# A change to a kernel

A Trainium2 kernel in raw Bass. Each change is traced through the code before it is run; then its result is given, and at the end why.

## The inputs

From the reference program:

~~~python
kernel_name = 'mk_xattn_ffn_d1_seqx_r8_2c07eb'
~~~

The reference program's inputs, by name, type and shape:

~~~text
x: float32 [16, 56, 256]
ctx_512: float32 [16, 1500, 64]
L0_xattn_Wq: float32 [256, 256]
L0_xattn_Wkv_expand: float32 [512, 64]
L0_xattn_Wout: float32 [256, 256]
L0_ffn_w_gate: float32 [1024, 256]
L0_ffn_w_up: float32 [1024, 256]
L0_ffn_w_down: float32 [256, 1024]
~~~

## The kernel

This version passes the check below. Parts that the changes do not touch are left out, as marked.

~~~python
from contextlib import ExitStack
from concourse import mybir
F32, BF16, F16 = mybir.dt.float32, mybir.dt.bfloat16, mybir.dt.float16
ALU = mybir.AluOpType
ACT = mybir.ActivationFunctionType
AX_X = mybir.AxisListType.X
P = 128
EPS = 1e-5
NEG = -3.0e38
MAGIC = 1.5 * 2.0 ** 23
CODED = MAGIC + 0x4600
NT_SLOT0 = 8
GU0 = NT_SLOT0
# ... lines 14 to 42 stand in the diff
           ('gpsimd', 'gpsimd'), ('vector', 'vector')]
FINISHER = ['gpsimd', 'gpsimd', 'gpsimd', 'gpsimd', 'gpsimd', 'vector', 'vector']
def xattn_ffn(nc, x, ctx_512, wq, wkv, wout, w_gate, w_up, w_down, out):
    B, S, C = x.shape
    L = ctx_512.shape[2]
    I = w_gate.shape[0]
    HD = 16
    R = 3
    NB = 4
    NH = C // HD
    T = B * S
    NT = T // P
    HALVES = C // P
    NP = B // 2
    PJ = NP // 2
    Q = 64
    RH = Q // HD
    HV = HD + 1
    CT = 2 * 2 * S
    KT = PJ * 2 * S
# ... lines 63 to 67 left out
    WN = I * C
    WF = WN // P
    PIECE = 1024
    NPIECE = WF // PIECE
    SCALE = float(HD) ** -0.5
    assert T % P == 0 and S <= Q and HALVES == 2 and NG == 2 and KT <= 512 and NT == 7 and L == Q and NP == GU0
# ... lines 74 to 82 stand in the diff
    for t in range(NT):
# ... lines 84 to 96 stand in the diff
    with ExitStack() as ctx:
        def sb(name, shape, dt=F32):
            return ctx.enter_context(nc.sbuf_tensor(name, shape, dt))
        def sem(name):
            return ctx.enter_context(nc.semaphore(name))
        x_sb = sb("x_sb", [P, NT, C])
        ctx_sb = sb("ctx_sb", [2 * S, PJ, 2, L])
        wq_sb = sb("wq_sb", [P, HALVES, C])
        wkv_in_sb = sb("wkv_in_sb", [P, 4, L])
        wkv_sb = sb("wkv_sb", [P, 4, 2, L])
        wo_sb = sb("wo_sb", [P, HALVES, C])
        wf_sb = sb("wf_sb", [P, 3, WF])
        xn_sb = sb("xn_sb", [P, 4, C])
        xnT = sb("xnT", [P, HALVES, T])
        wqT = sb("wqT", [P, HALVES, C])
        woT = sb("woT", [P, HALVES, C])
        wkvT = sb("wkvT", [P, 2 * C])
        ctxT = sb("ctxT", [P, KT + Q - S])
        kT = sb("kT", [P, 2, HALVES, KT])
        k_wide = sb("k_wide", [P, 2, HALVES, RH, KT])
        qT = sb("qT", [P, HALVES, B, Q])
# ... lines 118 to 130 left out
        minus_half = sb("minus_half", [P, 2])
        minus_magic = sb("minus_magic", [P, 1])
        table_in, table_out = sb("table_in", [P, 1]), sb("table_out", [P, 1])
        mean_w = sb("mean_w", [P, P])
        stats = sb("stats", [P, 2 * NT, 6])
        mv = sb("mv", [P, 2 * NT, 2])
        veps = sb("veps", [P, 2 * NT])
        negm = sb("negm", [P, 2 * NT])
        rstd = sb("rstd", [P, 2 * NT])
# ... lines 140 to 159 left out
        MI = [ctx.enter_context(nc.psum_tensor(f"bank{i}", [P, 512], F32)) for i in range(NB)]
        x_in = [sem(f"x_in{i}") for i in range(len(X_PARTS))]
        ctx_in = sem("ctx_in")
        ctx2_in = sem("ctx2_in")
        wkv_in, wq_in, wo_in, wkv_ready = sem("wkv_in"), sem("wq_in"), sem("wo_in"), sem("wkv_ready")
        wf_in = [sem(f"wf_in{i}") for i in range(3)]
        wt_in = [sem(f"wt_in{i}") for i in range(3)]
        out_done = sem("out_done")
        const_ready = sem("const_ready")
        pads_ready = sem("pads_ready")
        max_ready, stats_ready = sem("max_ready"), sem("stats_ready")
        y_amax_ready, y_scale_ready = sem("y_amax_ready"), sem("y_scale_ready")
        h_amax_ready, h_scale_ready = sem("h_amax_ready"), sem("h_scale_ready")
# ... lines 173 to 178 stand in the diff
        scores_written, sub_ready = sem("scores_written"), sem("sub_ready")
        exp_ready, rden_ready = sem("exp_ready"), sem("rden_ready")
        veps_ready, negm_ready, rstd_ready = sem("veps_ready"), sem("negm_ready"), sem("rstd_ready")
        y_ready = sem("y_ready")
        yint_ready = sem("yint_ready")
        asum_ready = sem("asum_ready")
        w_inv_ready = sem("w_inv_ready")
        w_int_ready, tern_ready = sem("w_int_ready"), sem("tern_ready")
        gu_written, silu_ready, h_ready = sem("gu_written"), sem("silu_ready"), sem("h_ready")
        gu_scale_ready = sem("gu_scale_ready")
        table_in_ready = sem("table_in_ready")
        warm_ready = sem("warm_ready")
        o_ready = sem("o_ready")
        r_ready = sem("r_ready")
        hint_ready = {(e, c): sem(f"hint_{e}{c}") for e in ("gpsimd", "vector") for c in range(NG)}
# ... lines 194 to 196 left out
        def wait_read(eng, *jobs):
            for bank in range(NB):
                counts = [misc_no[j] // NB + 1 for j in jobs if misc_no[j] % NB == bank]
                if counts:
                    eng.wait_ge(misc_read[bank], max(counts))
        def misc_read_at(job):
            return misc_read[misc_no[job] % NB], misc_no[job] // NB + 1
# ... lines 204 to 207 left out
        CONSTS = ["ident", "minus_half", "head_mask", "sel", "causal", "ident_h"]
        def const(eng, name):
            eng.wait_ge(const_ready, CONSTS.index(name) + 1)
        def x_part(t):
            return next(i for i, (a, b) in enumerate(X_PARTS) if a <= t < b)
        def widen(eng, ops, slot, engine):
            for c, hf, g in WIDENINGS.get((slot, engine), []):
                j0, j1 = KEY_GROUPS[c][g]
# ... lines 216 to 222 stand in the diff
        x_v = x.rearrange("b s c -> (b s) c").rearrange("(t p) c -> p t c", p=P)
        out_v = out.rearrange("b s c -> (b s) c").rearrange("(t p) c -> p t c", p=P)
        def round_h(eng, ops, engine, t, c):
            if ROUNDER[t][c] != engine:
                return
            eng.wait_ge(r_ready, t + 1)
            if t >= 2:
                eng.wait_ge(misc_written, misc_no[("ht", t - 2)] + 1)
            ops.tensor_scalar(h_int[:, t % 2, c, :], h_sb[:, t % 3, GC * c:GC * c + GC], r_tok[:, 1, t:t + 1], CODED,
# ... lines 232 to 238 stand in the diff
            elif kind == "ctx":
                c, par = divmod(i, 2)
# ... lines 241 to 246 stand in the diff
                eng.dma_start(wq_sb[:, :, :], wq.rearrange("(o p) c -> p o c", p=P)).then_inc(wq_in, 16)
            elif kind == "wo":
                eng.dma_start(wo_sb[:, :, :], wout.rearrange("(o p) c -> p o c", p=P)).then_inc(wo_in, 16)
            else:
                w = (w_gate, w_up, w_down)[i]
                eng.dma_start(wf_sb[:, i, :].rearrange("p (a c) -> p a c", c=w.shape[1]),
                              w.rearrange("(a p) c -> p a c", p=P)).then_inc(wf_in[i], 16)
        def read_misc(eng, copy, job):
            n = misc_no[job]
            kind, i = job[0], job[1]
            bank = MI[n % NB]
            eng.wait_ge(misc_written, n + 1)
            if kind == "wkvT":
                last = copy(wkvT[:, :], bank[:, :])
# ... lines 261 to 275 stand in the diff
                    last = copy(v_wide[:, VB * i:VB * i + VB, :, HV * par:HV * par + HD],
                                bank[:, :].rearrange("p (b h d) -> p b h d", b=VB, d=HD),
                                scale=parity_mask[:, par:par + 1])
            elif kind == "mean":
                last = copy(w_scale[:, i:i + 1], bank[:, 0:1], bias=EPS)
            elif kind == "tr":
                if i >= 2:
                    eng.wait_ge(misc_written, misc_no[("pv", i - 2)] + 1)
                n0 = 4 * 2 * S * job[2]
                last = copy(pT[:, i % 2, n0:n0 + 4 * 2 * S].rearrange("p (m b q) -> p m b q", m=4, b=2),
                            bank[:, :].rearrange("p (m b q) -> p m b q", m=4, b=2)[:, :, :, 0:S])
            elif kind == "aT":
                last = copy(attnT[:, :, 2 * S * i:2 * S * i + 2 * S].rearrange("p i (b q) -> p i b q", b=2),
                            bank[:, 0:C].rearrange("p (i b q) -> p i b q", i=HALVES, b=2)[:, :, :, 0:S])
            elif kind == "xqT":
                codes = bank[:, :].bitcast(F16)[:, 0:C].rearrange("p (i o) -> p i o", i=HALVES)
                last = copy(xqT[:, i, :, :], codes, scale=256.0, bias=-1536.0)
            elif kind == "ht":
                if i >= 2:
                    eng.wait_ge(misc_written, misc_no[("dn", i - 2)] + 1)
                last = copy(hT[:, i % 2, :, :], bank[:, :].bitcast(F16).rearrange("p (c q) -> p c q", c=NC8),
                            scale=256.0, bias=-1536.0)
            last.then_inc(misc_read[n % NB], 1)
        def read_misc_jobs(eng, copy, engine, s):
            for job in misc[s]:
                if reader(job) == engine:
                    read_misc(eng, copy, job)
# ... lines 303 to 316 left out
        def _(pool):
# ... lines 318 to 322 left out
            own = sem("pool_chain")
# ... lines 324 to 336 left out
            done(nc.gpsimd.tensor_tensor(head_mask[:, 0:RH], head_mask[:, 0:RH], head_mask[:, RH:2 * RH], ALU.add))
# ... lines 338 to 341 left out
            link(nc.gpsimd.affine_select(out=causal[0:Q, :], in_=causal[0:Q, :], compare_op=ALU.is_ge, fill=NEG,
                                         base=0, pattern=[[-1, S]], channel_multiplier=1))
            done(nc.gpsimd.affine_select(out=causal[Q:, :], in_=causal[Q:, :], compare_op=ALU.is_ge, fill=NEG,
                                         base=0, pattern=[[-1, S]], channel_multiplier=1))
# ... lines 346 to 382 stand in the diff
                if s in OP_AT:
                    moments_to_factors(NT + OP_AT[s])
            def second_rstd(s):
                if s in OP_AT:
                    power(NT + OP_AT[s])
            def second_layer_norm(s):
                if s in OP_AT:
                    t = OP_AT[s]
# ... lines 391 to 393 left out
                    normalise(NT + t, t, y_sb[:, t % 2, :], yn_ready)
            def round_tokens(s):
                if s in AMAX_AT:
                    t = AMAX_AT[s]
                    pool.wait_ge(y_ready, t + 1)
                    if t >= 2:
                        pool.wait_ge(misc_written, misc_no[("xqT", t - 2)] + 1)
                    nc.gpsimd.tensor_scalar(y_int[:, t % 2, :], y_sb[:, t % 2, :], r_tok[:, 0, t:t + 1], CODED,
                                            ALU.mult, ALU.add).then_inc(yint_ready, 1)
            def round_weights(s):
                for i in range(3 * NPIECE):
                    if s == ROUND_SLOTS[i]:
# ... lines 406 to 408 left out
                        nc.gpsimd.tensor_scalar(piece, piece, w_inv[:, w:w + 1], MAGIC, ALU.mult,
                                                ALU.add).then_inc(w_int_ready, 1)
# ... lines 411 to 414 left out
            def add_residual(s):
                t = s - DN0
                if 0 <= t < NT and FINISHER[t] != "vector":
                    wait_read(pool, ("dn", t))
                    nc.gpsimd.tensor_tensor(o_sb[:, t, :], o_sb[:, t, :], x_sb[:, t, :],
                                            ALU.add).then_inc(o_ready, 1)
# ... lines 421 to 437 left out
        def _(act):
            def load_tables(function):
                nc.scalar.activation(table_out[:, :], table_in[:, :], function)
            for name in ACT_LOADS:
                if name == "tables":
                    act.wait_ge(table_in_ready, 1)
                    load_tables(ACT.Exp)
                else:
# ... lines 446 to 452 stand in the diff
                    act.wait_ge(sub_ready, u + 1)
                    nc.scalar.activation(probs[:, u % R, :, 0:S], probs[:, u % R, :, 0:S],
                                         ACT.Exp).then_inc(exp_ready, 1)
# ... lines 456 to 466 stand in the diff
                    read_misc(act, copy, ("tr", u, 0))
                    read_misc(act, copy, ("tr", u, 1))
            def sum_magnitudes(s):
                if s in ABS_SLOTS:
                    w = ABS_SLOTS.index(s)
# ... lines 472 to 474 left out
            def ternary_signs(s):
                for i in range(3 * NPIECE):
                    if s == SIGN_SLOTS[i]:
# ... lines 478 to 482 left out
            def silu_gate(s, c):
                t = s - GU0
                if 0 <= t < NT:
# ... lines 486 to 490 left out
                    nc.scalar.activation(g_sb[:, t % 2, GC * c:GC * c + GC], SC[:, j % 4, :], ACT.Silu,
                                         scale=s_out[:, 0, t:t + 1]).then_inc(silu_ready, 1)
            def read_gated(s):
                if 0 <= s - HT0 < NT:
                    read_misc(act, copy, ("ht", s - HT0))
            def scale_down_product(s):
                t = s - DN0
                if 0 <= t < NT and FINISHER[t] != "vector":
                    n = misc_no[("dn", t)]
                    act.wait_ge(misc_written, n + 1)
                    act.wait_ge(dn_scale_ready, t + 1)
# ... lines 502 to 519 stand in the diff
        @block.vector
        def _(dve):
            def copy(dst, src, scale=None, bias=None):
                if bias is not None:
                    return nc.vector.tensor_scalar(dst, src, 1.0, bias, ALU.mult, ALU.add)
                if scale is not None:
                    return nc.vector.tensor_scalar(dst, src, scale, 1.0, ALU.mult, ALU.mult)
                return nc.vector.tensor_copy(dst, src)
            nc.vector.memset(table_in[:, :], 0.0).then_inc(table_in_ready, 1)
            nc.vector.memset(warm[:, :], 0.0).then_inc(warm_ready, 1)
            for par in range(2):
                for half in range(2):
                    rows = slice(Q * half, Q * half + Q)
# ... lines 533 to 535 left out
            nc.vector.memset(qT[:, :, :, S:], 0.0)
            nc.vector.memset(ctxT[:, KT:], 0.0)
            nc.vector.memset(pT[:, :, NH // 2 * 2 * S:], 1.0)
            nc.vector.memset(probs[:, :, :, S:], 0.0).then_inc(pads_ready, 1)
            def ln1_moments(first, last):
                for t in range(first, last):
                    dve.wait_ge(x_in[x_part(t)], 16)
                    nc.vector.bn_stats(stats[:, t, :], x_sb[:, t, :]).then_inc(stats_ready, 1)
                for t in range(first, last):
                    dve.wait_ge(stats_ready, t + 1)
                    nc.vector.bn_aggr(mv[:, t, :], stats[:, t, :]).then_inc(mv_ready, 1)
# ... lines 547 to 563 stand in the diff
                u = s
                if u < NP:
                    dve.wait_ge(scores_written, u + 1)
                    nc.vector.tensor_reduce(mx[:, u % R, :].rearrange("p (r h) -> p r h", r=2), scores_of(u), axis=AX_X,
                                            op=ALU.max).then_inc(max_ready, 1)
            def subtract_maxima(s):
                u = s
                if u < NP:
                    dve.wait_ge(max_ready, u + 1)
                    if u >= R:
                        dve.wait_ge(misc_written, misc_no[("tr", u - R, 1)] + 1)
                    nc.vector.tensor_tensor(probs[:, u % R, :, 0:S].rearrange("p (r h) k -> p r h k", r=2),
                                            scores_of(u),
# ... lines 577 to 584 stand in the diff
                    dve.wait_ge(misc_written, n + 1)
                    nc.vector.reciprocal(rden[:, u % 2, :, None], sums[:, :, HD:HV]).then_inc(rden_ready, 1)
                    dve.wait_ge(rden_ready, u + 1)
                    if u >= 2:
                        dve.wait_ge(misc_written, misc_no[("aT", u - 2)] + 1)
                    nc.vector.tensor_tensor(attn[:, u % 2, :].rearrange("p (h d) -> p h d", h=NH), sums[:, :, 0:HD],
# ... lines 591 to 599 stand in the diff
                if s in OP_AT:
                    t = OP_AT[s]
                    n = misc_no[("op", t)]
                    dve.wait_ge(misc_written, n + 1)
                    nc.vector.tensor_tensor(x_sb[:, t, :], MI[n % NB][:, 0:C], x_sb[:, t, :],
                                            ALU.add).then_inc(misc_read[n % NB], 1)
            def second_stats(s):
                if s in OP_AT:
                    t = OP_AT[s]
                    wait_read(dve, ("op", t))
                    nc.vector.bn_stats(stats[:, NT + t, :], x_sb[:, t, :]).then_inc(stats_ready, 1)
            def second_moments(s):
                if s in OP_AT:
                    t = OP_AT[s]
                    dve.wait_ge(stats_ready, NT + t + 1)
                    nc.vector.bn_aggr(mv[:, NT + t, :], stats[:, NT + t, :]).then_inc(mv_ready, 1)
# ... lines 616 to 621 left out
            def token_scales(s):
                if s in AMAX_AT:
                    t = AMAX_AT[s]
                    dve.wait_ge(y_amax_ready, t + 1)
                    nc.vector.tensor_scalar(s_tok[:, 0, t:t + 1], amax[:, 0, t:t + 1], 1.0 / 127.0, EPS,
                                            ALU.mult, ALU.add).then_inc(y_scale_ready, 1)
# ... lines 628 to 632 left out
            def gate_up_scales(s):
                if s in AMAX_AT:
# ... lines 635 to 637 left out
                    nc.vector.tensor_tensor(s_out[:, 0:2, t], w_scale[:, 0:2], s_tok[:, 0, t:t + 1].to_broadcast([P, 2]),
                                            ALU.mult).then_inc(gu_scale_ready, 1)
# ... lines 640 to 644 left out
            def gate_times_up(s, c):
                t = s - GU0
                if 0 <= t < NT:
# ... lines 648 to 653 left out
                    nc.vector.scalar_tensor_tensor(h_sb[:, t % 3, cols], SC[:, j % 4, :], s_out[:, 1, t:t + 1],
                                                   g_sb[:, t % 2, cols], ALU.mult, ALU.mult).then_inc(h_ready, 1)
# ... lines 656 to 661 left out
            def gated_scales(s):
                t = s - GU0
                if 0 <= t < NT:
                    dve.wait_ge(h_amax_ready, t + 1)
                    nc.vector.tensor_scalar(s_tok[:, 1, t:t + 1], amax[:, 1, t:t + 1], 1.0 / 127.0, EPS,
                                            ALU.mult, ALU.add).then_inc(h_scale_ready, 1)
            def invert_gated_scales(s):
                t = s - GU0
                if 0 <= t < NT:
# ... lines 671 to 673 left out
                    nc.vector.tensor_tensor(s_out[:, 2, t:t + 1], s_tok[:, 1, t:t + 1], w_scale[:, 2:3],
                                            ALU.mult).then_inc(dn_scale_ready, 1)
# ... lines 676 to 679 left out
            def add_down_product(s):
                t = s - DN0
                if 0 <= t < NT:
                    if FINISHER[t] != "vector":
                        return
                    n = misc_no[("dn", t)]
                    dve.wait_ge(misc_written, n + 1)
                    dve.wait_ge(dn_scale_ready, t + 1)
# ... lines 688 to 694 stand in the diff
                read_misc_banks(s)
                first_moments(s)
                token_scales(s)
                invert_token_scales(s)
                add_attention(s)
                second_stats(s)
                gate_up_scales(s)
                second_moments(s)
# ... lines 703 to 709 stand in the diff
                second_stats(s)
                gate_up_scales(s)
# ... lines 712 to 717 stand in the diff
                gated_scales(s)
                invert_gated_scales(s)
                round_gated(s, 0)
# ... lines 721 to 723 left out
        def _(pe):
            def mm(*a, **k):
                return nc.tensor.matmul(*a, **k)
            def take_bank(job):
                n = misc_no[job]
# ... lines 729 to 731 left out
            def write_values(i):
                jobs = [("v", i), ("v", i + 2)]
                assert misc_no[jobs[1]] == misc_no[jobs[0]] + 1
                wait_read(pe, ("wkvT", 0), ("ctxT", 0))
                pe.wait_ge(pads_ready, 1)
                both = [take_bank(job) for job in jobs]
                wv = wkvT[:, C:2 * C].rearrange("l (h e d) -> l e h d", e=2, d=HD)
                for b in range(VB):
                    c0 = S * (VB * i + b)
                    for half in range(2):
                        rows = slice(Q * half, Q * half + Q)
                        for par in range(2):
                            last = mm(both[half][Q * par:Q * par + Q, P * b:P * b + P], ctxT[rows, c0:c0 + Q],
                                      wv[rows, par, :, :], start=True, stop=True)
                            if b == VB - 1 and par == 1:
                                last.then_inc(misc_written, 1)
            def write_misc(job):
                kind, i = job[0], job[1]
# ... lines 750 to 753 left out
                bank = take_bank(job)
                if kind == "wkvT":
                    const(pe, "ident")
                    pe.wait_ge(wkv_ready, 1)
                    for o in range(4):
                        last = nc.tensor.transpose(bank[:, P * o:P * o + P],
                                                   wkv_sb[:, o, :, :].rearrange("p e l -> p (e l)"), ident[:, :])
                elif kind == "ctxT":
                    pe.wait_ge(ctx_in, 32)
                    pe.wait_ge(ctx2_in, 32)
                    for j in range(PJ):
# ... lines 765 to 774 stand in the diff
                    for a in range(HALVES):
                        for o in range(HALVES):
# ... lines 777 to 793 stand in the diff
                    last = mm(bank[:, 0:1], mean_w[:, :], asum[:, i:i + 1], start=True, stop=True)
                elif kind == "xqT":
                    pe.wait_ge(yint_ready, i + 1)
                    const(pe, "ident_h")
                    codes = y_int[:, i % 2, :].bitcast(F16)
                    for a in range(HALVES):
                        last = nc.tensor.transpose(bank[:, :].bitcast(F16)[:, P * a:P * a + P],
                                                   codes[:, 2 * P * a:2 * P * a + 2 * P:2], ident_h[:, :])
                last.then_inc(misc_written, 1)
            def scores(s):
                u = s
                if u >= NP:
                    return
                c, j = divmod(u, PJ)
                b = 2 * (u % 2)
                if u >= 2:
                    pe.wait_ge(sub_ready, u - 1)
# ... lines 811 to 818 stand in the diff
                for r in range(2):
                    rows = slice(Q * r, Q * r + Q)
                    for par in range(2):
                        out_ = SC[Q * par:Q * par + Q, b + r, 0:2 * CT].rearrange("p (h k) -> p h k", k=S)
                        mm(out_, sel[rows, :], causal[rows, None, :].to_broadcast([Q, 2 * RH, S]), start=True, stop=False)
                for hf in range(HALVES):
                    for r in range(2):
                        rows = slice(Q * r, Q * r + Q)
                        for par in range(2):
                            c0 = S * (2 * j + par)
                            out_ = SC[Q * par:Q * par + Q, b + r, CT * hf:CT * hf + CT]
                            last = mm(out_.rearrange("p (h k) -> p h k", k=S), qT[rows, hf, 2 * u + par, :],
                                      k_wide[rows, c, hf, :, c0:c0 + S], start=False, stop=(hf == HALVES - 1))
                last.then_inc(scores_written, 1)
            def transpose_probabilities(s):
                u = s - 1
                if 0 <= u < NP:
                    pe.wait_ge(exp_ready, u + 1)
                    for r in range(2):
                        bank = take_bank(("tr", u, r))
# ... lines 839 to 843 left out
                        last.then_inc(misc_written, 1)
            def products_with_v(s):
                u = s - 1
                if 0 <= u < NP:
                    bank = take_bank(("pv", u))
                    wait_read(pe, ("tr", u, 0), ("tr", u, 1), ("v", u // 2))
                    for m in range(NH // 2):
                        r, hf, e = m // 4, m % 4 // 2, m % 2
                        jp = 4 * hf + 2 * r + e
                        for par in range(2):
                            c0 = 2 * S * m + S * par
# ... lines 855 to 862 stand in the diff
                    for a in range(HALVES):
                        last = nc.tensor.transpose(bank[:, P * a:P * a + P], attn[:, u % 2, P * a:P * a + P], ident[:, :])
                    last.then_inc(misc_written, 1)
            def gate_up(s, c):
                t = s - GU0
                if 0 <= t < NT:
                    for w in range(2):
                        j = 4 * t + 2 * c + w
                        if j == 0:
                            pe.wait_ge(sub_ready, NP)
# ... lines 873 to 893 left out
            def output_projection(s):
                if s in OP_AT:
                    t = OP_AT[s]
                    need = (P * (t + 1) - 1) // (2 * S)
                    bank = take_bank(("op", t))
                    wait_read(pe, ("woT", 0), *[("aT", u) for u in range(need + 1)])
# ... lines 900 to 902 left out
                    last.then_inc(misc_written, 1)
            def transpose_gated(s):
                t = s - HT0
                if 0 <= t < NT:
# ... lines 907 to 914 left out
                    last.then_inc(misc_written, 1)
            def down_projection(s):
                t = s - DN0
                if 0 <= t < NT:
                    bank = take_bank(("dn", t))
# ... lines 920 to 922 left out
                    for c in range(NC8):
                        last = mm(bank[:, 0:C], hT[:, t % 2, c, :], wdT[:, :, c, :],
                                  start=(c == 0), stop=(c == NC8 - 1))
# ... lines 926 to 943 stand in the diff
_INS = ["x", "ctx_512", "L0_xattn_Wq", "L0_xattn_Wkv_expand", "L0_xattn_Wout",
        "L0_ffn_w_gate", "L0_ffn_w_up", "L0_ffn_w_down"]
_OUTS = [((16, 56, 256), "float32")]
# ... lines 947 to 963 left out
~~~

## The check

Each version is built for the chip and then run in the instruction-level simulator with its race detector on. The run must end, and the outputs must be finite and agree with the reference within bounds. A version can fail by a data race, a semaphore race, a deadlock, NaN or inf, wrong values, a read of memory that it has not written, or a refusal by the build. The simulator fills memory that was never written with NaN and refuses most reads of bytes that still belong to an earlier tile.

## Change 1, to the kernel above

~~~diff
--- before.py
+++ after.py
@@ -14,29 +14,33 @@
 HT0 = GU0 + 2
 DN0 = HT0 + 1
 OP_SLOTS = [3, 4, 5, 6, 7, 8, 9]
-AMAX_SLOTS = [4, 5, 6, 7, 8, 9, 10]
-XQ_SLOTS = [5, 6, 7, 8, 9, 10, 11]
-LN1_SLOTS = [0, 0, 1]
-ABS_SLOTS = [0, 1, 2]
-MEAN_SLOTS = [1, 2, 3]
-ROUND_SLOTS = [2, 2, 3, 4, 4, 5]
-SIGN_SLOTS = [3, 3, 4, 5, 5, 6]
+AMAX_SLOTS = [4, 5, 6, 7, 8, 10, 11]
+XQ_SLOTS = [5, 6, 7, 8, 10, 12, 13]
+LN1_SLOTS = {-1: [2], 0: [3], 1: [4], 2: [5], 3: [6]}
+ABS_SLOTS = [1, 2, 3]
+MEAN_SLOTS = [2, 3, 4]
+ROUND_SLOTS = [3, 3, 4, 4, 5, 5]
+SIGN_SLOTS = [4, 4, 5, 5, 6, 6]
 WARM_PRODUCTS = 9
 WARM_MORE = {('wkvT', 0): 3, ('ctxT', 0): 2}
 X_PARTS = [(0, 2), (2, 4), (4, 7)]
 SYNC_LOADS = ['x0', 'ctx0', 'ctx1', 'x1', 'x2', 'f0', 'wo0', 'f1', 'f2']
-ACT_LOADS = ['wkv0', 'wq0', 'ctx2', 'ctx3', 'tables']
-MISC_JOBS = {-1: [('wkvT', 0), ('ctxT', 0), ('wqT', 0), ('k', 0, 0), ('k', 0, 1), ('xT', 0), ('xT', 1), ('q', 0)],
-             0: [('v', 0), ('v', 2), ('xT', 2), ('xT', 3), ('q', 1)],
-             1: [('k', 1, 0), ('k', 1, 1), ('xT', 4), ('xT', 5), ('woT', 0)],
-             2: [('v', 1), ('v', 3), ('q', 2)],
-             3: [('xT', 6)],
-             4: [('q', 3)]}
-VECTOR_READS = [('ctxT', 0), ('xT', 1), ('k', 0, 1), ('woT', 0)]
+ACT_LOADS = ['wkv0', 'wq0', 'ctx2', 'ctx3', 'tables', 'twice']
+K_FIRST, K_REST, K_ALL = (0, 1), (1, 4), (0, 4)
+MISC_JOBS = {-1: [('wkvT', 0), ('ctxT', 0), ('wqT', 0), ('k', 0, K_FIRST, (0, 1)), ('xT', 0), ('q', 0, 1)],
+             0: [('k', 0, K_REST, (0,)), ('k', 0, K_REST, (1,)), ('xT', 1), ('v', 0), ('v', 2), ('q', 1, 2)],
+             1: [('xT', 2), ('xT', 3), ('q', 2, 4)],
+             2: [('k', 1, K_ALL, (0,)), ('k', 1, K_ALL, (1,)), ('v', 1), ('v', 3)],
+             3: [('woT', 0), ('xT', 4), ('xT', 5), ('q', 4, 6)],
+             4: [('xT', 6)],
+             5: [('q', 6, 8)]}
+VECTOR_READS = [('ctxT', 0), ('xT', 1), ('k', 0, K_REST, (1,)), ('woT', 0)]
+EXP_BEHIND = {0: 6}
 KEY_GROUPS = [[(0, 1), (1, 2), (2, 4)], [(0, 2), (2, 4)]]
-WIDENINGS = {(-1, 'vector'): [(0, 0, 0), (0, 1, 0)],
-             (-1, 'gpsimd'): [(0, 0, 1), (0, 1, 1)],
-             (0, 'gpsimd'): [(0, 0, 2), (0, 1, 2)],
+WIDENINGS = {(-1, 'vector'): [(0, 0, 0)],
+             (-1, 'gpsimd'): [(0, 1, 0)],
+             (0, 'gpsimd'): [(0, 0, 1), (0, 1, 1)],
+             (1, 'gpsimd'): [(0, 0, 2), (0, 1, 2)],
              (2, 'gpsimd'): [(1, 0, 0), (1, 1, 0)],
              (3, 'gpsimd'): [(1, 0, 1), (1, 1, 1)]}
 ROUNDER = [('gpsimd', 'gpsimd'), ('gpsimd', 'gpsimd'), ('gpsimd', 'gpsimd'), ('gpsimd', 'gpsimd'), ('gpsimd', 'gpsimd'),
@@ -74,9 +78,13 @@
     SLOTS = DN0 + NT
     OP_AT = {s: t for t, s in enumerate(OP_SLOTS)}
     AMAX_AT = {s: t for t, s in enumerate(AMAX_SLOTS)}
-    for slots in (OP_SLOTS, AMAX_SLOTS, LN1_SLOTS, ABS_SLOTS, MEAN_SLOTS, ROUND_SLOTS, SIGN_SLOTS):
+    for slots in (OP_SLOTS, AMAX_SLOTS, ABS_SLOTS, MEAN_SLOTS, ROUND_SLOTS, SIGN_SLOTS):
         assert slots == sorted(slots)
-    assert len(OP_AT) == len(AMAX_AT) == NT and LN1_SLOTS[-1] < OP_SLOTS[0]
+    assert len(OP_AT) == len(AMAX_AT) == NT
+    DV = 2
+    assert [t for s in sorted(LN1_SLOTS) for t in LN1_SLOTS[s]] == list(range(DV, NT)) and max(LN1_SLOTS) <= OP_SLOTS[0]
+    K_JOBS = [job for s in sorted(MISC_JOBS) for job in MISC_JOBS[s] if job[0] == "k"]
+    Q_JOBS = [job for s in sorted(MISC_JOBS) for job in MISC_JOBS[s] if job[0] == "q"]
     misc = {s: list(MISC_JOBS.get(s, [])) for s in range(-1, SLOTS)}
     for w in range(3):
         misc[MEAN_SLOTS[w]] += [("mean", w)]
@@ -84,13 +92,14 @@
         misc[XQ_SLOTS[t]] += [("xqT", t)]
     misc_no = {job: n for n, job in enumerate(misc[-1])}
     for s in range(SLOTS):
-        at_jobs = [("aT", s - 2)] if 0 <= s - 2 < NP else []
+        at_jobs = [("aT", s - 2)] if 0 <= s - 2 < NP - 1 else []
         tr_jobs = [("tr", s - 1, 0), ("tr", s - 1, 1)] if 0 <= s - 1 < NP else []
         op_jobs = [("op", OP_AT[s])] if s in OP_AT else []
         pv_jobs = [("pv", s - 1)] if 0 <= s - 1 < NP else []
         ht_jobs = [("ht", s - HT0)] if 0 <= s - HT0 < NT else []
         dn_jobs = [("dn", s - DN0)] if 0 <= s - DN0 < NT else []
-        for job in at_jobs + tr_jobs + misc[s] + op_jobs + pv_jobs + ht_jobs + dn_jobs:
+        at_last = [("aT", NP - 1)] if s == NP else []
+        for job in at_jobs + tr_jobs + misc[s] + op_jobs + pv_jobs + at_last + ht_jobs + dn_jobs:
             misc_no[job] = len(misc_no)
     def reader(job):
         return "vector" if job in VECTOR_READS else "scalar"
@@ -173,6 +182,7 @@
         dn_scale_ready = sem("dn_scale_ready")
         mv_ready = sem("mv_ready")
         xn_ready, yn_ready = sem("xn_ready"), sem("yn_ready")
+        xn_first, rstd_first = sem("xn_first"), sem("rstd_first")
         kw_ready = [[sem(f"kw_ready{c}{g}") for g in range(len(KEY_GROUPS[c]))] for c in range(2)]
         misc_written = sem("misc_written")
         misc_read = [sem(f"misc_read{i}") for i in range(NB)]
@@ -216,7 +226,7 @@
                 cols = slice(2 * S * j0, 2 * S * j1)
                 n = 2 * S * (j1 - j0)
                 const(eng, "head_mask")
-                wait_read(eng, ("k", c, hf))
+                wait_read(eng, *[job for job in K_JOBS if job[1] == c and job[2][0] <= j0 < job[2][1] and hf in job[3]])
                 ops.tensor_tensor(k_wide[:, c, hf, :, cols], kT[:, c, hf, None, cols].to_broadcast([P, RH, n]),
                                   head_mask[:, 0:RH, None].to_broadcast([P, RH, n]),
                                   ALU.mult).then_inc(kw_ready[c][g], 1)
@@ -232,7 +242,7 @@
                               ALU.mult, ALU.add).then_inc(hint_ready[engine, c], 1)
         block = ctx.enter_context(nc.Block())
         def load(eng, name):
-            kind, i = name[:-1], int(name[-1])
+            kind, i = (name[:-1], int(name[-1])) if name[-1].isdigit() else (name, 0)
             if kind == "x":
                 a, b = X_PARTS[i]
                 eng.dma_start(x_sb[:, a:b, :], x_v[:, a:b, :]).then_inc(x_in[i], 16)
@@ -241,6 +251,10 @@
                 b0 = 2 * PJ * c + par
                 eng.dma_start(ctx_sb[S * par:S * par + S, :, c, :],
                               ctx_512[b0:2 * PJ * (c + 1):2, 0:S, :].rearrange("b k l -> k b l")).then_inc((ctx_in, ctx2_in)[c], 16)
+            elif kind == "twice":
+                eng.wait_ge(wkv_in, 16)
+                nc.scalar.activation(wkv_sb[:, :, :, :], wkv_in_sb[:, :, None, :].to_broadcast([P, 4, 2, L]),
+                                     ACT.Copy).then_inc(wkv_ready, 1)
             elif kind == "wkv":
                 eng.dma_start(wkv_in_sb[:, :, :], wkv.rearrange("(o p) c -> p o c", p=P)).then_inc(wkv_in, 16)
             elif kind == "wq":
@@ -261,15 +275,19 @@
             elif kind == "ctxT":
                 last = copy(ctxT[:, 0:KT], bank[:, 0:KT])
             elif kind == "k":
-                last = copy(kT[:, i, job[2], :], bank[:, 0:KT])
+                (j0, j1), hfs = job[2:]
+                n = 2 * S * (j1 - j0)
+                last = copy(kT[:, i, hfs[0]:hfs[-1] + 1, 2 * S * j0:2 * S * j1],
+                            bank[:, 0:len(hfs) * n].rearrange("p (i k) -> p i k", i=len(hfs)))
             elif kind in ("wqT", "woT"):
                 last = copy((wqT if kind == "wqT" else woT)[:, :, :],
                             bank[:, :].rearrange("p (i o) -> p i o", i=HALVES))
             elif kind == "xT":
                 last = copy(xnT[:, :, P * i:P * i + P], bank[:, 0:C].rearrange("p (i o) -> p i o", i=HALVES))
             elif kind == "q":
-                last = copy(qT[:, :, 4 * i:4 * i + 4, 0:S],
-                            bank[:, 0:2 * CT].rearrange("p (i b q) -> p i b q", i=HALVES, q=S), scale=SCALE)
+                p0, p1 = job[1:]
+                last = copy(qT[:, :, 2 * p0:2 * p1, 0:S],
+                            bank[:, 0:2 * CT * (p1 - p0) // 2].rearrange("p (i b q) -> p i b q", i=HALVES, q=S), scale=SCALE)
             elif kind == "v":
                 eng.wait_ge(pads_ready, 1)
                 for par in range(2):
@@ -346,37 +364,34 @@
             const(pool, "causal")
             link(nc.gpsimd.memset(ident_h[:, :], 0.0))
             done(diagonal(ident_h[:, :], 0, P))
-            def moments_to_factors(i, n=1):
-                pool.wait_ge(mv_ready, i + n)
-                nc.gpsimd.tensor_scalar(veps[:, i:i + n], mv[:, i:i + n, 1], 1.0, EPS,
-                                        ALU.mult, ALU.add).then_inc(veps_ready, n)
-                nc.gpsimd.tensor_scalar(negm[:, i:i + n], mv[:, i:i + n, 0], -1.0, 1.0,
-                                        ALU.mult, ALU.mult).then_inc(negm_ready, n)
-            def power(i, n=1):
-                pool.wait_ge(veps_ready, i + n)
-                nc.gpsimd.tensor_tensor(rstd[:, i:i + n], veps[:, i:i + n], minus_half[:, 0:n],
-                                        ALU.pow).then_inc(rstd_ready, n)
+            def moments_to_factors(i):
+                pool.wait_ge(mv_ready, i + 1)
+                nc.gpsimd.tensor_scalar(veps[:, i:i + 1], mv[:, i:i + 1, 1], 1.0, EPS,
+                                        ALU.mult, ALU.add).then_inc(veps_ready, 1)
+                nc.gpsimd.tensor_scalar(negm[:, i:i + 1], mv[:, i:i + 1, 0], -1.0, 1.0,
+                                        ALU.mult, ALU.mult).then_inc(negm_ready, 1)
+            def power(i):
+                pool.wait_ge(veps_ready, i + 1 - DV)
+                nc.gpsimd.tensor_tensor(rstd[:, i:i + 1], veps[:, i:i + 1], minus_half[:, 0:1],
+                                        ALU.pow).then_inc(rstd_ready, 1)
             def normalise(i, t, dst, ready):
-                pool.wait_ge(negm_ready, i + 1)
-                pool.wait_ge(rstd_ready, i + 1)
+                pool.wait_ge(negm_ready, i + 1 - DV)
+                pool.wait_ge(rstd_ready, i + 1 - DV)
                 nc.gpsimd.tensor_scalar(dst, x_sb[:, t, :], negm[:, i:i + 1], rstd[:, i:i + 1],
                                         ALU.add, ALU.mult).then_inc(ready, 1)
-            def ln1(t):
-                if t >= 4:
-                    pool.wait_ge(misc_written, misc_no[("xT", t - 4)] + 1)
-                normalise(t, t, xn_sb[:, t % 4, :], xn_ready)
-            for t in range(0, 4, 2):
-                moments_to_factors(t, 2)
-                power(t, 2)
-                ln1(t)
-                ln1(t + 1)
+            def first_layer_norm(s):
+                for t in LN1_SLOTS.get(s, []):
+                    moments_to_factors(t)
+                    power(t)
+                    if t >= 4:
+                        pool.wait_ge(misc_written, misc_no[("xT", t - 4)] + 1)
+                    normalise(t, t, xn_sb[:, t % 4, :], xn_ready)
+            for t in range(DV):
+                pool.wait_ge(mv_ready, t + 1)
+                nc.gpsimd.tensor_scalar(rstd[:, t:t + 1], mv[:, t, 1:2], EPS, -0.5,
+                                        ALU.add, ALU.pow).then_inc(rstd_first, 1)
+            first_layer_norm(-1)
             widen(pool, nc.gpsimd, -1, "gpsimd")
-            def first_layer_norm(s):
-                for i, at in enumerate(LN1_SLOTS):
-                    if s == at:
-                        moments_to_factors(4 + i)
-                        power(4 + i)
-                        ln1(4 + i)
             def widen_k(s):
                 widen(pool, nc.gpsimd, s, "gpsimd")
             def second_variance(s):
@@ -446,7 +461,9 @@
                     load(act, name)
             def copy(dst, src, scale=1.0, bias=0.0):
                 return nc.scalar.activation(dst, src, ACT.Copy, scale=scale, bias=bias)
-            read_misc_jobs(act, copy, "scalar", -1)
+            for job in misc[-1]:
+                if reader(job) == "scalar":
+                    read_misc(act, copy, job)
             def exponentials(s):
                 u = s
                 if 0 <= u < NP:
@@ -456,11 +473,13 @@
             def load_silu_tables(s):
                 if s == NP - 1:
                     load_tables(ACT.Silu)
-            def read_misc_banks(s):
-                read_misc_jobs(act, copy, "scalar", s)
-            def read_attention(s):
-                if 0 <= s - 2 < NP:
-                    read_misc(act, copy, ("aT", s - 2))
+            def read_misc_banks(s, first, last):
+                jobs = [job for job in misc[s] if reader(job) == "scalar"]
+                for job in jobs[first:last]:
+                    read_misc(act, copy, job)
+            def read_attention(u):
+                if 0 <= u < NP:
+                    read_misc(act, copy, ("aT", u))
             def read_probabilities(s):
                 u = s - 1
                 if 0 <= u < NP:
@@ -502,18 +521,22 @@
                     nc.scalar.activation(o_sb[:, t, :], MI[n % NB][:, 0:C], ACT.Copy,
                                          scale=s_out[:, 2, t:t + 1]).then_inc(misc_read[n % NB], 1)
             for s in range(NT_SLOT0):
-                read_attention(s)
+                read_attention(s - 2)
                 read_probabilities(s)
+                read_misc_banks(s, 0, EXP_BEHIND.get(s, 0))
                 exponentials(s)
-                read_misc_banks(s)
+                read_misc_banks(s, EXP_BEHIND.get(s, 0), None)
                 ternary_signs(s)
                 sum_magnitudes(s)
                 load_silu_tables(s)
             for s in range(NT_SLOT0, SLOTS):
-                read_attention(s)
+                if s == NT_SLOT0:
+                    read_attention(s - 2)
                 read_probabilities(s)
-                read_misc_banks(s)
+                read_misc_banks(s, 0, None)
                 silu_gate(s, 0)
+                if s == NT_SLOT0:
+                    read_attention(s - 1)
                 silu_gate(s, 1)
                 read_gated(s)
                 scale_down_product(s)
@@ -547,17 +570,18 @@
             def scores_of(u):
                 b = 2 * (u % 2)
                 return SC[:, b:b + 2, 0:2 * CT].rearrange("p r (h k) -> p r h k", k=S)
-            ln1_moments(0, 2)
-            dve.wait_ge(wkv_in, 16)
-            nc.vector.tensor_copy(wkv_sb[:, :, :, :],
-                                  wkv_in_sb[:, :, None, :].to_broadcast([P, 4, 2, L])).then_inc(wkv_ready, 1)
-            read_misc(dve, copy, ("ctxT", 0))
-            ln1_moments(2, 4)
-            nc.vector.memset(mean_w[:, :], 1.0 / WN).then_inc(pads_ready, 1)
+            for t in range(DV):
+                ln1_moments(t, t + 1)
+                dve.wait_ge(rstd_first, t + 1)
+                nc.vector.tensor_scalar(xn_sb[:, t, :], x_sb[:, t, :], mv[:, t, 0:1], rstd[:, t:t + 1],
+                                        ALU.subtract, ALU.mult).then_inc(xn_first, 1)
             for job in misc[-1]:
-                if reader(job) == "vector" and job != ("ctxT", 0):
+                if reader(job) == "vector":
                     read_misc(dve, copy, job)
             widen(dve, nc.vector, -1, "vector")
+            nc.vector.memset(mean_w[:, :], 1.0 / WN).then_inc(pads_ready, 1)
+            for t in LN1_SLOTS[-1]:
+                ln1_moments(t, t + 1)
             def read_misc_banks(s):
                 read_misc_jobs(dve, copy, "vector", s)
             def score_maxima(s):
@@ -577,8 +601,7 @@
                                             mx[:, u % R, :].rearrange("p (r h) -> p r h", r=2)[:, :, :, None]
                                             .to_broadcast([P, 2, NH // 2, S]),
                                             ALU.subtract).then_inc(sub_ready, 1)
-            def divide_by_sums(s):
-                u = s - 2
+            def divide_by_sums(u):
                 if 0 <= u < NP:
                     n = misc_no[("pv", u)]
                     sums = MI[n % NB][:, 0:NH * HV].rearrange("p (h d) -> p h d", h=NH)
@@ -591,9 +614,8 @@
                                             rden[:, u % 2, :, None].to_broadcast([P, NH, HD]),
                                             ALU.mult).then_inc(misc_read[n % NB], 1)
             def first_moments(s):
-                for i, at in enumerate(LN1_SLOTS):
-                    if s == at:
-                        ln1_moments(4 + i, 5 + i)
+                for t in LN1_SLOTS.get(s, []):
+                    ln1_moments(t, t + 1)
             def widen_k(s):
                 widen(dve, nc.vector, s, "vector")
             def add_attention(s):
@@ -688,7 +710,7 @@
                     nc.vector.scalar_tensor_tensor(o_sb[:, t, :], MI[n % NB][:, 0:C], s_out[:, 2, t:t + 1],
                                                    x_sb[:, t, :], ALU.mult, ALU.add).then_inc(misc_read[n % NB], 1)
             for s in range(NT_SLOT0):
-                divide_by_sums(s)
+                divide_by_sums(s - 2)
                 score_maxima(s)
                 token_maxima(s)
                 subtract_maxima(s)
@@ -703,7 +725,8 @@
                 invert_weight_scale(s)
                 widen_k(s)
             for s in range(NT_SLOT0, SLOTS):
-                divide_by_sums(s)
+                if s == NT_SLOT0:
+                    divide_by_sums(s - 2)
                 token_maxima(s)
                 add_attention(s)
                 token_scales(s)
@@ -712,6 +735,8 @@
                 invert_token_scales(s)
                 second_moments(s)
                 read_misc_banks(s)
+                if s == NT_SLOT0:
+                    divide_by_sums(s - 1)
                 gate_times_up(s, 0)
                 gate_times_up(s, 1)
                 gated_maxima(s)
@@ -765,10 +790,13 @@
                         last = nc.tensor.transpose(bank[:, 2 * S * j:2 * S * j + 2 * S], ctx_sb[:, j, :, :].rearrange("p c l -> p (c l)"),
                                                    ident[0:2 * S, 0:2 * S])
                 elif kind == "k":
-                    hf = job[2]
                     rows = slice(Q * i, Q * i + Q)
+                    (j0, j1), hfs = job[2:]
+                    n = 2 * S * (j1 - j0)
                     wait_read(pe, ("wkvT", 0), ("ctxT", 0))
-                    last = mm(bank[:, 0:KT], wkvT[rows, P * hf:P * hf + P], ctxT[rows, 0:KT], start=True, stop=True)
+                    for k, hf in enumerate(hfs):
+                        last = mm(bank[:, n * k:n * k + n], wkvT[rows, P * hf:P * hf + P],
+                                  ctxT[rows, 2 * S * j0:2 * S * j1], start=True, stop=True)
                 elif kind in ("wqT", "woT"):
                     pe.wait_ge(wq_in if kind == "wqT" else wo_in, 16)
                     w = wq_sb if kind == "wqT" else wo_sb
@@ -777,17 +805,22 @@
                             last = nc.tensor.transpose(bank[:, C * a + P * o:C * a + P * o + P],
                                                        w[:, o, P * a:P * a + P], ident[:, :])
                 elif kind == "xT":
-                    pe.wait_ge(xn_ready, i + 1)
+                    if i < DV:
+                        pe.wait_ge(xn_first, i + 1)
+                    else:
+                        pe.wait_ge(xn_ready, i + 1 - DV)
                     for a in range(HALVES):
                         last = nc.tensor.transpose(bank[:, P * a:P * a + P], xn_sb[:, i % 4, P * a:P * a + P],
                                                    ident[:, :])
                 elif kind == "q":
-                    t = (CT * (i + 1) - 1) // P
+                    p0, p1 = job[1:]
+                    n = 2 * S * (p1 - p0)
+                    t = (2 * S * p1 - 1) // P
                     wait_read(pe, ("wqT", 0), *[("xT", n) for n in range(t + 1)])
                     for o in range(HALVES):
                         for a in range(HALVES):
-                            last = mm(bank[:, CT * o:CT * o + CT], wqT[:, a, P * o:P * o + P],
-                                      xnT[:, a, CT * i:CT * i + CT], start=(a == 0), stop=(a == HALVES - 1))
+                            last = mm(bank[:, n * o:n * o + n], wqT[:, a, P * o:P * o + P],
+                                      xnT[:, a, 2 * S * p0:2 * S * p1], start=(a == 0), stop=(a == HALVES - 1))
                 elif kind == "mean":
                     pe.wait_ge(pads_ready, 2)
                     pe.wait_ge(asum_ready, i + 1)
@@ -811,8 +844,7 @@
                 if u == 0:
                     const(pe, "causal")
                     pe.wait_ge(pads_ready, 1)
-                if u % 2 == 0:
-                    wait_read(pe, ("q", u // 2))
+                wait_read(pe, *[job for job in Q_JOBS if job[1] == u])
                 for g, (j0, _) in enumerate(KEY_GROUPS[c]):
                     if j0 == j:
                         pe.wait_ge(kw_ready[c][g], HALVES)
@@ -855,8 +887,7 @@
                             last = mm(bank[Q * par:Q * par + Q, 2 * HV * jp:2 * HV * jp + 2 * HV], pT[:, u % 2, c0:c0 + Q],
                                       v_wide[:, 2 * u + par, jp, :], start=True, stop=True)
                     last.then_inc(misc_written, 1)
-            def transpose_attention(s):
-                u = s - 2
+            def transpose_attention(u):
                 if 0 <= u < NP:
                     bank = take_bank(("aT", u))
                     wait_read(pe, ("pv", u))
@@ -926,18 +957,21 @@
                     last.then_inc(misc_written, 1)
             for s in range(NT_SLOT0):
                 scores(s)
-                transpose_attention(s)
+                transpose_attention(s - 2)
                 transpose_probabilities(s)
                 misc_products(s)
                 output_projection(s)
                 products_with_v(s)
             for s in range(NT_SLOT0, SLOTS):
-                transpose_attention(s)
+                if s == NT_SLOT0:
+                    transpose_attention(s - 2)
                 transpose_probabilities(s)
                 misc_products(s)
                 output_projection(s)
                 products_with_v(s)
                 gate_up(s, 0)
+                if s == NT_SLOT0:
+                    transpose_attention(s - 1)
                 gate_up(s, 1)
                 transpose_gated(s)
                 down_projection(s)
~~~

### Trace

1. Hunks in order.
 - Slot tables: `AMAX_SLOTS`, `XQ_SLOTS`, `ABS_SLOTS`, `MEAN_SLOTS`, `ROUND_SLOTS` and `SIGN_SLOTS` shift. `LN1_SLOTS` becomes a dict. k and q jobs get new tuples. `WIDENINGS` is split anew, and `'twice'` and `EXP_BEHIND` are added.
 - Asserts: relaxed to `max(LN1_SLOTS) <= OP_SLOTS[0]`; `DV`, `K_JOBS` and `Q_JOBS` are new.
 - `misc_no`: aT of the last pair moves behind pv in slot 8.
 - Semaphores: `xn_first` and `rstd_first`.
 - `widen`: waits on a computed job list.
 - `load`: `twice` writes `wkv_sb` on ScalarE.
 - `read_misc`: k and q copies are reshaped.
 - Pool: first layer norm per slot; rstd of tokens 0 and 1 by one `tensor_scalar` with pow.
 - ScalarE: misc reads split around the exponentials; aT 7 read between silu halves.
 - VectorE: normalises tokens 0 and 1, moves the `mean_w` memset, loses the wkv copy.
 - PE: k, xT and q products; score waits; aT order.

2. Numbers: S=56, C=256, Q=64, NP=8, PJ=4, CT=224, KT=448, NB=4. Misc numbers in slot -1: wkvT 0, ctxT 1, wqT 2, k(0,K_FIRST) 3, xT0 4, q(0,1) 5. In slot 0: kR0 6, kR1 7, xT1 8, v0 9, v2 10, q(1,2) 11.

3. Does the `misc_no` order match PE issue? In slot 8 PE issues aT6, tr 7, misc, op, pv 7, gate_up half 0, aT7. The table gives at_jobs (6), tr, misc, op, pv, at_last. Slot 9 has no aT on either side. They agree.

4. Is `wkv_sb` still written before use? ScalarE waits `wkv_in` 16, writes all of [P,4,2,L] and increments `wkv_ready`; PE has `pe.wait_ge(wkv_ready, 1)`. `'twice'` ends in a letter, so the `isdigit` branch yields i=0. That is closed.

5. First layer norm, tokens 0 and 1: VectorE increments `mv_ready`; Pool waits `mv_ready, t + 1`, writes `rstd[:, t]` and increments `rstd_first`; VectorE waits for that and writes `xn_sb[:, t]`; PE waits `xn_first, i + 1`. VectorE's read of its own `mv` is ordered through Pool's wait. The Trainium skill does not say whether Pool takes pow with an immediate in `tensor_scalar`; both operands are [P,1] in SBUF.

6. Counters for later tokens: `power(2)` waits `veps_ready` 1, and the first norm gives five increments in all. `power(7)` waits 6. That needs first_layer_norm(3) before second_variance(3) on Pool; the Pool loop is in left-out lines, so nothing is claimed. `xn_sb[:, 0]` is rewritten for t=4 behind xT0 being written, which itself follows `xn_first`.

7. Shapes. k first: two products of 112 columns in bank columns 0:224, copied as [P,2,112]. K_REST: 336 columns, one half. K_ALL: 448. q(0,1): 224 columns; q(2,4): 448. All fit in 512. Each q needs xT up to `(2*S*p1-1)//P`: 0, 1, 3, 5, 6; all are written before it in PE order.

8. Does each read release the right bank? `read_misc` starts with `n = misc_no[job]`, takes `bank = MI[n % NB]`, and ends with `last.then_inc(misc_read[n % NB], 1)`. In between, the new k branch runs `n = 2 * S * (j1 - j0)`. This rebinds the same local `n`. For K_FIRST n becomes 112, for K_REST 336, for K_ALL 448; each is 0 mod 4. So every k read increments `misc_read[0]`, whatever its bank. The old branch did not touch `n`. The q branch of `read_misc` does not either, and PE's `n` in `write_misc` only sizes columns; the `("xT", n)` comprehension has its own scope.

9. Effect on k number 3 (bank 3). ScalarE reads, in order, wkvT (`misc_read[0]`=1), wqT (`misc_read[2]`=1), k (`misc_read[0]`=2 instead of `misc_read[3]`=1), xT0 (`misc_read[0]`=3), q.

10. Who is released too soon? PE's q(0,1) runs `wait_read(pe, ("wqT", 0), ("xT", 0))`. xT0 is number 4, bank 0, count 4//4+1 = 2, so the wait is `misc_read[0]` >= 2. The k read meets it. The copy that writes `xnT[:, :, 0:128]` is ScalarE's next instruction, and its own increment makes 3.
 q's own bank, number 5, bank 1, follows the ctxT read, which says nothing of xT0.

11. Is some other order hidden? VectorE reads ctxT only after both `xn_first` increments, and k waits on ctxT, so PE writes k and then xT0 without delay and stops at q's wait. ScalarE finishes k, and then PE's matmul with moving operand `xnT[:, a, 0:112]` and ScalarE's write of those columns run with nothing between them. Engines run in parallel and meet only at semaphores, as the Trainium skill's overview states. `misc_written` orders PE's transposes before ScalarE's copy, not the copy before the later q product. So the read and write of `xnT` are unordered, and the read may also find bytes never written.

12. Who is held for ever? VectorE's widen(-1) waits for k number 3, which is `misc_read[3]` >= 1. Increments of bank 3 come next from number 7, also a k (it would go to `misc_read[0]`), then from 11. VectorE stops there. `kw_ready[0][0]` stays below 2, so PE stops at scores(0); number 11 is never written. Pool stops as well, since `mv_ready` 3 comes after the widening on VectorE. That is a certain hang, but later than q(0,1), which PE issues before scores(0).

13. Remaining places, briefly. `kw_ready[0][0]` would take one increment each from VectorE and Pool, and PE waits for the total of 2, so both are needed. AMAX and XQ slots: xqT4 in slot 10 and gate_up 4 in slot 12, xqT5 in 12 for 13, xqT6 in 13 for 14, all in order. MEAN 2,3,4 follow ABS 1,2,3; ROUND and SIGN follow them. `mean_w` stays behind `pads_ready` 2.

14. Weighing: the rebound `n` in the k branch sends the release to the wrong semaphore. The first consequence is q(0,1) reading `xnT` with no order against ScalarE's copy from xT0; the second is the hang at `misc_read[3]`. The race is met earlier, with the race detector on, so it is the forecast; the hang is the nearest alternative, and an unwritten read of the same `xnT` bytes comes after that.

Verdict before the run: it fails with a data race (chance of passing: 2 in 100).

### Result

The version was refused by the build.

~~~text
AssertionError: tensor_scalar on nc.gpsimd: op0=add and op1=pow must each be one of bypass, add, subtract, mult, max, min, is_equal, is_gt, is_ge, is_le, is_lt, the Pool engine's TENSOR_SCALAR op set (neuron-cc: NCC_IXCG966 "Instruction engine check failed (Pool)"; a bit-vector op pair is a Vector-engine-only form there, NCC_IBIR766). not_equal and the bit-vector ops run on nc.vector.tensor_scalar; divide, pow, mod and abs_max on neither engine's tensor_scalar
  line 995, in kernel: xattn_ffn(nc, *args)
  line 334, in xattn_ffn: @block.gpsimd
  line 391, in _: nc.gpsimd.tensor_scalar(rstd[:, t:t + 1], mv[:, t, 1:2], EPS, -0.5,
~~~

## Trying a fix

The build refuses Pool's `nc.gpsimd.tensor_scalar(rstd[:, t:t + 1], ...)`, reported at line 391: `op0=add` is in Pool's set, `op1=pow` is not. Change 1 fused the variance offset and the power for tokens 0 and 1. The message bars pow from VectorE's `tensor_scalar` too, so moving the instruction is no cure. A repair can supply `veps` first, then pow by `tensor_tensor` with `minus_half`, as `power` does, with a wait between. Counting both extra `veps` writes on `veps_ready` makes `power` wait for `i + 1`; `rstd_first` remains the signal to VectorE. No other printed `tensor_scalar` uses pow. The separate fault of steps 8 to 12, the rebound `n` in the k read, needs its own name as well.

~~~diff
--- before.py
+++ after.py
@@ -277,7 +277,7 @@
             elif kind == "k":
                 (j0, j1), hfs = job[2:]
-                n = 2 * S * (j1 - j0)
+                width = 2 * S * (j1 - j0)
                 last = copy(kT[:, i, hfs[0]:hfs[-1] + 1, 2 * S * j0:2 * S * j1],
-                            bank[:, 0:len(hfs) * n].rearrange("p (i k) -> p i k", i=len(hfs)))
+                            bank[:, 0:len(hfs) * width].rearrange("p (i k) -> p i k", i=len(hfs)))
             elif kind in ("wqT", "woT"):
                 last = copy((wqT if kind == "wqT" else woT)[:, :, :],
@@ -372,5 +372,5 @@
                                         ALU.mult, ALU.mult).then_inc(negm_ready, 1)
             def power(i):
-                pool.wait_ge(veps_ready, i + 1 - DV)
+                pool.wait_ge(veps_ready, i + 1)
                 nc.gpsimd.tensor_tensor(rstd[:, i:i + 1], veps[:, i:i + 1], minus_half[:, 0:1],
                                         ALU.pow).then_inc(rstd_ready, 1)
@@ -389,6 +389,9 @@
             for t in range(DV):
                 pool.wait_ge(mv_ready, t + 1)
-                nc.gpsimd.tensor_scalar(rstd[:, t:t + 1], mv[:, t, 1:2], EPS, -0.5,
-                                        ALU.add, ALU.pow).then_inc(rstd_first, 1)
+                nc.gpsimd.tensor_scalar(veps[:, t:t + 1], mv[:, t:t + 1, 1], 1.0, EPS,
+                                        ALU.mult, ALU.add).then_inc(veps_ready, 1)
+                pool.wait_ge(veps_ready, t + 1)
+                nc.gpsimd.tensor_tensor(rstd[:, t:t + 1], veps[:, t:t + 1], minus_half[:, 0:1],
+                                        ALU.pow).then_inc(rstd_first, 1)
             first_layer_norm(-1)
             widen(pool, nc.gpsimd, -1, "gpsimd")
~~~

Pool's pow now takes the form that `power` already uses. `veps_ready` reaches 2 before token 2, so `power(2)` waits for 3 and `power(7)` for 8. `const(pool, "causal")` covers `minus_half`. With `width`, each k read releases its own bank, which removes the race and hang of steps 10 to 12. The remaining risk is the left-out Pool loop and left-out waits that the new slot tables may disturb; a pass is likelier than not. Chance of passing: 77 in 100.

The patched version passed the check.

The build accepts the two-step form, and the run ends within bounds; the patched version was not run on a chip. The patch cures the refusal and keeps the change, giving up only the single fused instruction for tokens 0 and 1 and adding a wait on `veps_ready` between the two. A semaphore of their own would have left the count in `power` alone. No version with only the other two hunks was run, so the run does not prove the `width` hunk necessary.

## Why change 1 failed

The deciding rule comes from the message: Pool takes an op pair in `tensor_scalar` only if both ops are in that instruction's set, so the legality of an op belongs to the instruction and the engine together. Before the change the power of every token went through `tensor_tensor` with `minus_half`, which the build accepts. The assertion fires while the kernel function is traced, before any instruction runs.

On a chip. The build refuses this version, so no program exists and nothing reaches a chip.

The trace in hindsight. Step 5 stood at the refused line. It left open whether Pool takes pow in `tensor_scalar` and went on with the operands' shapes, and step 14 dropped the open question. The diff gave the warning: the removed and the new `power` both use `tensor_tensor` with a `minus_half` tile, where an immediate would have been simpler. A refusal by the build precedes any race.

The second fault, in steps 8 to 12, follows by the code, but no run reached it. The patched version does not have it. Ranking that race first was the error.

To carry over. When a change puts an op into another instruction or on another engine, check it against the op set that the builder allows for that instruction on that engine, since `pow` accepted by `tensor_tensor` on Pool was refused there. An op whose legality stays open belongs in the final ranking, because a refusal would come before any fault that needs a run.
